# Graph layer: edge messages, segment sums and gated node update

A Trainium2 kernel in Tile, and a series of changes to it. Each change is traced through the code, then its result is given.

The kernel normalises node features, keeps them transposed in `hT_all`, and stores a scaled two-part fp16 product with `w1a` in `A`. Edges are taken in 782 groups of up to four 128-edge tiles, 157 windows in all: source rows come by indirect gather or one by one through `run_jobs`, TensorE forms messages in `pre`, and `seg` sums them into `SEG[k]` with one-hot matrices. A `node(k)` generator carries window sums forward in `TOT` and `DEG` and does the gated update; `step_nodes` advances these generators four times per group, with counted waits, `HOLD` and `FREE`. `tc.manual_schedule()` keeps the order of the code, and Tile adds the waits between engines and gives pool slots at first writes. If a window check sets `flag`, general loops recompute the sums and every output row.

## The inputs

The reference program's inputs, by name, type and shape:

~~~text
x: float32 [12500, 128]
src: int32 [400000]
dst: int32 [400000]
edge_attr_32: float32 [400000, 32]
L0_gnn_w1: float32 [288, 128]
L0_gnn_b1: float32 [128]
L0_gnn_w2: float32 [128, 128]
L0_gnn_b2: float32 [128]
L0_gnn_w_ih: float32 [128, 384]
L0_gnn_b_ih: float32 [384]
L0_gnn_w_hh: float32 [128, 384]
L0_gnn_b_hh: float32 [384]
~~~

## The kernel

This version passes the check below.

~~~python
from contextlib import ExitStack
import concourse.bass as bass
import concourse.tile as tile
from concourse import mybir
from concourse._compat import with_exitstack
from concourse.masks import make_identity
F32 = mybir.dt.float32
F16 = mybir.dt.float16
I32 = mybir.dt.int32
U8 = mybir.dt.uint8
ET = mybir.EngineType
AF = mybir.ActivationFunctionType
ALU = mybir.AluOpType
AX = mybir.AxisListType
N, E, D, DE = 12500, 400000, 128, 32
T = E // 128
SUP = 20
GRP = 4
GPS = SUP // GRP
SUP0 = T % SUP
NS = T // SUP + 1
W = 128 - DE
LAST = N - W
NT = -(-N // 128)
NFULL = N // 128
BAT = (4,) + (8,) * 11 + (NFULL - 92, 1)
RAW = 20
GBUFS = 19
EARLY = 11
PLACE = 8
LOAD = 16
STEP = {"act": 4, "dve": 4, "sp": 2}
SPREAD = {"act": 33, "dve": 45, "sp": 5}
NR = 12672
H_AT = 16512
SCALE = 16.0
FREE, HOLD = -1, -2
@with_exitstack
def tile_gnn(ctx: ExitStack, tc: tile.TileContext, x, src, srcT, dstT, eaT, w1, b1, w2T, b2,
             wih, bih, whh, bhh, out):
    nc = tc.nc
    ctx.enter_context(tc.manual_schedule())
    const = ctx.enter_context(tc.tile_pool(name="const", bufs=1))
    hT_all = const.tile([128, N], F32, name="hT_all")
    h_bytes = hT_all.bitcast(U8)
    gp = ctx.enter_context(tc.tile_pool(name="gp", bufs=GBUFS))
    p2 = ctx.enter_context(tc.tile_pool(name="p2", bufs=2))
    p4 = ctx.enter_context(tc.tile_pool(name="p4", bufs=8))
    p3i = ctx.enter_context(tc.tile_pool(name="p3i", bufs=3))
    early = ExitStack()
    ge = early.enter_context(tc.tile_pool(name="ge", bufs=EARLY, side="right"))
    ps2 = ctx.enter_context(tc.tile_pool(name="ps2", bufs=2, space=bass.MemoryType.PSUM))
    ps1 = ctx.enter_context(tc.tile_pool(name="ps1", bufs=1, space=bass.MemoryType.PSUM))
    dram = ctx.enter_context(tc.tile_pool(name="dram", bufs=1, space=bass.MemoryType.DRAM))
    groups = []
    def tiles(k):
        return (0 if k == 0 else SUP0 + (k - 1) * SUP, SUP0 + k * SUP)
    for k in range(NS):
        t, end = tiles(k)
        while t < end:
            n = min(GRP, end - t)
            groups.append((k, t, n))
            t += n
    NG = len(groups)
    first = {}
    last = {}
    for g, (k, t, n) in enumerate(groups):
        first.setdefault(k, g)
        last[k] = g
    JOBS0 = 2 * EARLY + GBUFS
    BEGIN = {"act": JOBS0, "dve": JOBS0, "sp": 150}
    mode, order = {}, {}
    for m, n in SPREAD.items():
        order[m] = []
    for m, n in SPREAD.items():
        lo = BEGIN[m] + 30
        for i in range(n):
            g = lo + int((i + 0.5) * (NG - 4 - lo) / n)
            while g in mode:
                g += 1
            mode[g] = m
            order[m].append(g)
    CH = PLACE * SUP
    src_i = {}
    def indices(c):
        if c * CH < T:
            n = min(CH, T - c * CH)
            src_i[c] = p3i.tile([128, CH], I32, name="src_i")
            nc.sync.dma_start(src_i[c][:, :n], srcT[:, c * CH:c * CH + n])
    indices(0)
    NPL = -(-NS // PLACE)
    dst_i = {}
    def dst_tile(c):
        if c >= NPL:
            return
        t0, t1 = tiles(c * PLACE)[0], tiles(min(NS, (c + 1) * PLACE) - 1)[1]
        dst_i[c] = p3i.tile([128, PLACE * SUP], I32, name="dst_i", bufs=2)
        nc.sync.dma_start(dst_i[c][:, :t1 - t0], dstT[:, t0:t1])
    ident = const.tile([128, 128], F32, name="ident")
    make_identity(nc, ident)
    unscale = const.tile([128, 128], F16, name="unscale")
    nc.vector.tensor_scalar(unscale, ident, 1.0 / SCALE, None, op0=ALU.mult)
    iota = const.tile([128, W], F16, name="iota")
    nc.gpsimd.iota(iota, pattern=[[1, W]], base=0, channel_multiplier=0,
                   allow_small_or_imprecise_dtypes=True)
    A = dram.tile([N, 2 * D], F16, name="A")
    stats = [dram.tile([NT * 128, 1], F32, name=f"stats{i}") for i in range(2)]
    S = dram.tile([NR, D + 1], F32, name="S")
    G = {}
    def early_group(g):
        return g < EARLY or EARLY + GBUFS <= g < 2 * EARLY + GBUFS
    taker, rings = {}, {True: [], False: []}
    for g in range(NG):
        if g not in mode:
            ring = rings[early_group(g)]
            size = EARLY if early_group(g) else GBUFS
            taker[g] = ring[-size] if len(ring) >= size else -1
            ring.append(g)
    def gather(g):
        if g >= NG:
            return
        if g in mode:
            return
        k, t0, n = groups[g]
        pool = ge if early_group(g) else gp
        G[g] = pool.tile([128, GRP, D], F32, name="G")
        table = x if g < RAW else A
        rows = G[g] if g < RAW else G[g].bitcast(F16)
        for j in range(n):
            c, i = divmod(t0 + j, CH)
            nc.gpsimd.indirect_dma_start(
                out=rows[:, j, :], out_offset=None, in_=table,
                in_offset=bass.IndirectOffsetOnAxis(ap=src_i[c][:, i:i + 1], axis=0))
    for g in range(RAW):
        gather(g)
    w1a = const.tile([128, D], F32, name="w1a")
    nc.scalar.dma_start(w1a, w1[0:128, :])
    eps = const.tile([128, 1], F32, name="eps")
    nc.vector.memset(eps, 1e-5)
    ones = const.tile([1, 128], F32, name="ones")
    nc.vector.memset(ones, 1.0)
    brow = const.tile([33, 512], F32, name="brow")
    nc.vector.memset(brow, 0.0)
    TOT = [const.tile([128, 2 * W], F32, name=f"TOT{i}") for i in range(2)]
    DEG = [const.tile([33, 2 * W], F32, name=f"DEG{i}") for i in range(2)]
    for i in range(2):
        nc.vector.memset(TOT[i], 0.0)
        nc.vector.memset(DEG[i], 0.0)
        nc.vector.memset(DEG[i][32:33, :W], 1.0)
    def bn(pool, xs, P, n):
        b = pool.tile([128, SUP, 6], F32, name="bn")
        mv = pool.tile([128, SUP, 2], F32, name="mv")
        for j in range(n):
            nc.vector.bn_stats(b[:P, j, :], xs(j))
        for j in range(n):
            nc.vector.bn_aggr(mv[:P, j, :], b[:P, j, :])
        return mv
    def bn_sqrt(pool, mv, P, n):
        s = pool.tile([128, SUP], F32, name="s")
        nc.scalar.activation(s[:P, :n], mv[:P, :n, 1], AF.Sqrt, bias=eps[:P, :])
        return mv, s
    def bn_fin(pool, st, mvs, P, n):
        mv, s = mvs
        y = pool.tile([128, SUP], F32, name="y")
        nc.vector.reciprocal(y[:P, :n], s[:P, :n])
        v = pool.tile([128, SUP], F32, name="v")
        nc.vector.tensor_scalar(v[:P, :n], mv[:P, :n, 1], 1e-5, -0.5, op0=ALU.add, op1=ALU.mult)
        nc.vector.tensor_tensor(v[:P, :n], v[:P, :n], y[:P, :n], op=ALU.mult)
        nc.vector.tensor_tensor(v[:P, :n], v[:P, :n], y[:P, :n], op=ALU.mult)
        nc.vector.scalar_tensor_tensor(st[:P, :n, 0], v[:P, :n], 1.5, y[:P, :n],
                                       op0=ALU.add, op1=ALU.mult)
        nc.vector.scalar_tensor_tensor(st[:P, :n, 1], mv[:P, :n, 0], -1.0, st[:P, :n, 0],
                                       op0=ALU.mult, op1=ALU.mult)
    def relu_norm(o, xi, st):
        nc.scalar.activation(o, xi, AF.Relu, bias=st[:, 1:2], scale=st[:, 0:1])
    st_all = const.tile([128, NT, 2], F32, name="st_all")
    nc.vector.memset(st_all[:, NFULL, :], 0.0)
    with tc.tile_pool(name="pp", bufs=3) as pp:
        bats = [(sum(BAT[:b]), n) for b, n in enumerate(BAT)]
        xs = {}
        def PB(b):
            return 128 if bats[b][0] < NFULL else N - NFULL * 128
        def nodes(t, i0, n, P):
            return t[i0 * 128:i0 * 128 + n * P, :].rearrange("(i p) f -> p i f", p=P)
        def load(b):
            if b < len(bats):
                i0, n = bats[b]
                P = PB(b)
                xs[b] = pp.tile([128, 8, D], F32, name="xs", bufs=5)
                nc.sync.dma_start(xs[b][:P, :n, :], nodes(x, i0, n, P))
        mvs, asb = {}, {}
        def stat(b):
            if b < len(bats):
                i0, n = bats[b]
                mvs[b] = bn(pp, lambda j: xs[b][:PB(b), j, :], PB(b), n)
        def sqr(b):
            if b < len(bats):
                mvs[b] = bn_sqrt(pp, mvs[b], PB(b), bats[b][1])
        def fin(b):
            if b < len(bats):
                i0, n = bats[b]
                bn_fin(pp, st_all[:, i0:i0 + n, :], mvs.pop(b), PB(b), n)
        for b in range(5):
            load(b)
        w1b = const.tile([128, D], F32, name="w1b")
        nc.sync.dma_start(w1b, w1[128:256, :])
        wih_s = const.tile([128, 3 * D], F32, name="wih_s")
        nc.sync.dma_start(wih_s, wih)
        whh_s = const.tile([128, 3 * D], F32, name="whh_s")
        nc.sync.dma_start(whh_s, whh)
        w2T_s = const.tile([128, D], F32, name="w2T_s")
        nc.sync.dma_start(w2T_s, w2T)
        b2_s = const.tile([128, 1], F32, name="b2_s")
        nc.sync.dma_start(b2_s, b2.rearrange("(f o) -> f o", o=1))
        rows = const.tile([1, 6 * D + D], F32, name="rows")
        nc.sync.dma_start(rows[:, 0:384], bih.rearrange("(o f) -> o f", o=1))
        nc.sync.dma_start(rows[:, 384:768], bhh.rearrange("(o f) -> o f", o=1))
        nc.sync.dma_start(rows[:, 768:896], b1.rearrange("(o f) -> o f", o=1))
        RW = []
        for i in range(3):
            r = const.tile([128, D], F32, name=f"RW{i}")
            nc.sync.dma_start(r[W:128, :], w1[256:288, :])
            RW.append(r)
        indices(1)
        base_d = const.tile([1, NS - 1], I32, name="base_d")
        nc.sync.dma_start(base_d, dstT[0:1, SUP0::SUP])
        dst_tile(0)
        stat(0)
        sqr(0)
        fin(0)
        stat(1)
        sqr(1)
        chunks = [(b, c) for b, (i0, n) in enumerate(bats) for c in range(0, n, 4)]
        def chunk(q):
            b, c = chunks[q]
            i0, n = bats[b]
            return b, i0, c, min(n, c + 4), PB(b), (i0 + c) * 128
        pts, pas = {}, {}
        NC = len(chunks)
        for q in range(NC + 3):
            if q < NC:
                b, i0, c, e, P, n0 = chunk(q)
                if c == 0:
                    stat(b + 2)
                    fin(b + 1)
            if 1 <= q <= NC:
                b, i0, c, e, P, n0 = chunk(q - 1)
                pts[q - 1] = ps2.tile([128, 512], F32, name="oh")
                for j in range(c, e):
                    nc.tensor.transpose(pts[q - 1][:, (j - c) * P:(j - c + 1) * P],
                                        xs[b][:P, j, :], ident[:P, :P])
                if e == bats[b][1]:
                    load(b + 5)
            if q >= 3:
                b, i0, c, e, P, n0 = chunk(q - 3)
                if c == 0:
                    asb[b] = pp.tile([128, 8, 2 * D], F16, name="asb", bufs=2)
                hi, lo = asb[b][:P, c:e, :D], asb[b][:P, c:e, D:]
                pa = pas.pop(q - 3)[:P, :e - c, :]
                nc.scalar.activation(hi, pa, AF.Copy, scale=SCALE)
            if q < NC:
                b, i0, c, e, P, n0 = chunk(q)
                for j in range(c, e):
                    relu_norm(xs[b][:P, j, :], xs[b][:P, j, :], st_all[:P, i0 + j, :])
                if e == bats[b][1]:
                    sqr(b + 2)
            if 1 <= q <= NC:
                b, i0, c, e, P, n0 = chunk(q - 1)
                copy = nc.scalar.copy if q % 4 == 0 else nc.vector.tensor_copy
                copy(hT_all[:, n0:n0 + (e - c) * P], pts.pop(q - 1)[:, :(e - c) * P])
            if q >= 3:
                b, i0, c, e, P, n0 = chunk(q - 3)
                nc.vector.scalar_tensor_tensor(lo, pa, SCALE, hi, op0=ALU.mult,
                                               op1=ALU.subtract)
                if e == bats[b][1]:
                    nc.sync.dma_start(nodes(A, i0, e, P), asb[b][:P, :e, :])
            if 2 <= q <= NC + 1:
                b, i0, c, e, P, n0 = chunk(q - 2)
                pas[q - 2] = ps2.tile([128, GRP, D], F32, name="pre")
                for j in range(c, e):
                    nc.tensor.matmul(pas[q - 2][:P, j - c, :],
                                     hT_all[:, n0 + (j - c) * P:n0 + (j - c + 1) * P], w1a,
                                     start=True, stop=True)
        pt = ps2.tile([128, 512], F32, name="oh")
        stT = pp.tile([NT, 2, 128], F32, name="stT", bufs=1)
        for i in range(2):
            nc.tensor.transpose(pt[:NT, i * 128:(i + 1) * 128], st_all[:, :, i], ident)
        nc.vector.tensor_copy(stT.rearrange("i c p -> i (c p)"), pt[:NT, :256])
        for i in range(2):
            nc.sync.dma_start(stats[i].rearrange("(i p) o -> i (p o)", p=128), stT[:, i, :])
    p3 = ctx.enter_context(tc.tile_pool(name="p3", bufs=3, reuse_waits="tile"))
    base_f = const.tile([1, NS], F32, name="base_f")
    nc.vector.tensor_copy(base_f[:, 1:], base_d)
    nc.vector.memset(base_f[:, 0:1], 0.0)
    nc.vector.tensor_scalar(base_f, base_f, float(LAST), 0.0, op0=ALU.min, op1=ALU.max)
    base_i = const.tile([1, NS], I32, name="base_i")
    nc.vector.tensor_copy(base_i, base_f)
    base_b = const.tile([128, NS], F32, name="base_b")
    pm = ps1.tile([128, 512], F32, name="misc")
    nc.tensor.matmul(pm[:, :NS], ones, base_f, start=True, stop=True)
    nc.vector.tensor_copy(base_b, pm[:, :NS])
    dloc = const.tile([128, T], F16, name="dloc")
    lim = const.tile([128, 2, NPL], F32, name="lim")
    def place(c):
        if c >= NPL:
            return
        k0, k1 = c * PLACE, min(NS, (c + 1) * PLACE)
        t0, t1 = tiles(k0)[0], tiles(k1 - 1)[1]
        df = p2.tile([128, PLACE * SUP], F32, name="dst_f")
        nc.vector.tensor_copy(df[:, :t1 - t0], dst_i.pop(c)[:, :t1 - t0])
        if k0 == 0:
            nc.vector.tensor_copy(dloc[:, :SUP0], df[:, :SUP0])
        kb = max(k0, 1)
        tb = tiles(kb)[0]
        nc.vector.tensor_tensor(
            dloc[:, tb:t1].rearrange("p (k t) -> p k t", t=SUP),
            df[:, tb - t0:t1 - t0].rearrange("p (k t) -> p k t", t=SUP),
            base_b[:, kb:k1, None].to_broadcast([128, k1 - kb, SUP]), op=ALU.subtract)
        nc.vector.tensor_reduce(lim[:, 0, c:c + 1], dloc[:, t0:t1], AX.X, ALU.max)
        nc.vector.tensor_reduce(lim[:, 1, c:c + 1], dloc[:, t0:t1], AX.X, ALU.min)
    place(0)
    dst_tile(1)
    b1b = const.tile([128, D], F32, name="b1b")
    pm = ps1.tile([128, 512], F32, name="nd")
    nc.tensor.matmul(pm[:, :D], ones, rows[:, 768:896], start=True, stop=True)
    nc.vector.tensor_copy(b1b, pm[:, :D])
    w2ih = const.tile([128, 3 * D], F32, name="w2ih")
    delta_r = const.tile([1, NS - 1], F32, name="delta_r")
    delta_c = const.tile([1, NS - 1], F32, name="delta_c")
    delta_i = const.tile([1, NS - 1], I32, name="delta_i")
    def node_setup():
        nc.vector.tensor_tensor(delta_r, base_f[:, 1:], base_f[:, :-1], op=ALU.subtract)
        nc.vector.tensor_scalar(delta_c, delta_r, float(W), 0.0, op0=ALU.min, op1=ALU.max)
        nc.vector.tensor_copy(delta_i, delta_c)
        pm = ps1.tile([128, 512], F32, name="nd")
        nc.tensor.matmul(pm[:, :384], w2T_s, wih_s, start=True, stop=True)
        nc.vector.tensor_copy(w2ih, pm[:, :384])
        pm = ps1.tile([128, 512], F32, name="misc")
        nc.tensor.matmul(pm[0:1, :384], b2_s, wih_s, start=True, stop=True)
        nc.vector.tensor_copy(brow[0:1, :384], pm[0:1, :384])
        nc.vector.tensor_tensor(rows[:, 0:256], rows[:, 0:256], rows[:, 384:640], op=ALU.add)
        nc.vector.tensor_copy(brow[32:33, 0:384], rows[:, 0:384])
        nc.vector.tensor_copy(brow[32:33, 384:512], rows[:, 640:768])
    flag = const.tile([1, 1], I32, name="flag")
    def check_windows():
        m = const.tile([128, 2], F32, name="lim1")
        nc.vector.tensor_reduce(m[:, 0:1], lim[:, 0, :], AX.X, ALU.max)
        nc.vector.tensor_reduce(m[:, 1:2], lim[:, 1, :], AX.X, ALU.min)
        bad = const.tile([128, 2], F32, name="bad")
        nc.vector.tensor_scalar(bad[:, 0:1], m[:, 0:1], float(W - 1), None, op0=ALU.is_gt)
        nc.vector.tensor_scalar(bad[:, 1:2], m[:, 1:2], 0.0, None, op0=ALU.is_lt)
        one = const.tile([128, 1], F32, name="one")
        nc.vector.tensor_tensor(one, bad[:, 0:1], bad[:, 1:2], op=ALU.max)
        pm = ps1.tile([128, 512], F32, name="misc")
        nc.tensor.transpose(pm[0:1, :128], one, ident)
        f = const.tile([1, 4], F32, name="flags")
        nc.vector.tensor_reduce(f[:, 0:1], pm[0:1, :128], AX.X, ALU.max)
        nc.vector.tensor_tensor(delta_r, delta_r, delta_c, op=ALU.not_equal)
        nc.vector.tensor_reduce(f[:, 1:2], delta_r, AX.X, ALU.max)
        nc.vector.tensor_scalar(f[:, 2:3], base_f[:, NS - 1:NS], float(LAST), None,
                                op0=ALU.not_equal)
        nc.vector.tensor_reduce(f[:, 3:4], f[:, 0:3], AX.X, ALU.max)
        nc.vector.tensor_copy(flag, f[:, 3:4])
    Ls, xw, sw, hw, hwT, regs, dcol, OH, RT, HE, SEG = ({} for _ in range(11))
    def fetch(k):
        if k >= NS:
            return
        t0, t1 = tiles(k)
        Ls[k] = p3.tile([128, SUP * 128], F32, name="L", bufs=2)
        nc.sync.dma_start(Ls[k][W:128, :(t1 - t0) * 128], eaT[:, t0 * 128:t1 * 128])
    def fetch_window(k):
        if k >= NS:
            return
        b = nc.sync.value_load(base_i[0:1, k:k + 1], min_val=0, max_val=LAST)
        regs[k] = b
        xw[k] = p4.tile([W, D], F32, name="xw")
        nc.sync.dma_start(xw[k], x[bass.ds(b, W), :])
        sw[k] = p4.tile([W, 2], F32, name="sw")
        for i in range(2):
            nc.sync.dma_start(sw[k][:, i:i + 1], stats[i][bass.ds(b, W), :])
        dcol[k] = p4.tile([W, GPS], F32, name="dcol")
    def window(k):
        if k >= NS:
            return
        hw[k] = p4.tile([W, D], F32, name="hw")
        relu_norm(hw[k], xw[k], sw[k])
        yield
        pm = ps1.tile([128, 512], F32, name="misc")
        nc.tensor.transpose(pm[:, :W], hw[k], ident[:W, :W])
        yield
        hwT[k] = p4.tile([128, W], F32, name="hwT")
        nc.scalar.copy(hwT[k], pm[:, :W])
        yield
        pm = ps1.tile([128, 512], F32, name="misc")
        nc.tensor.matmul(pm[:W, :D], hwT[k], w1b, start=True, stop=True)
        yield
        nc.vector.tensor_tensor(RW[k % 3][:W, :], pm[:W, :D], b1b[:W, :], op=ALU.add)
    def onehot(g):
        if g >= NG:
            return
        k, t0, n = groups[g]
        OH[g] = gp.tile([128, GRP, W], F32, name="OH", bufs=7)
        nc.vector.tensor_tensor(
            OH[g][:, :n, :], dloc[:, t0:t0 + n, None].to_broadcast([128, n, W]),
            iota[:, None, :].to_broadcast([128, n, W]), op=ALU.is_equal)
    def raw_h(g):
        if g < RAW:
            for j in range(groups[g][2]):
                relu_norm(G[g][:, j, :], G[g][:, j, :], HE[g][:, j, :])
    def raw_stats(g):
        if g < RAW:
            n = groups[g][2]
            HE[g] = bn_sqrt(p2, bn(p2, lambda j: G[g][:, j, :], 128, n), 128, n)
    def raw_fin(g):
        if g < RAW:
            n = groups[g][2]
            st = p2.tile([128, GRP, 2], F32, name="st_raw", bufs=4)
            bn_fin(p2, st[:, :n, :], HE[g], 128, n)
            HE[g] = st
    PT, PP = {}, {}
    def flip(g):
        if g >= NG:
            return
        k, t0, n = groups[g]
        PT[g] = ps2.tile([128, 512], F32, name="oh")
        for j in range(n):
            nc.tensor.transpose(PT[g][:W, j * 128:(j + 1) * 128], OH[g][:, j, :], ident)
    def unflip(g):
        if g >= NG:
            return
        k, t0, n = groups[g]
        c0 = (t0 - tiles(k)[0]) * 128
        nc.scalar.activation(Ls[k][:W, c0:c0 + n * 128], PT.pop(g)[:W, :n * 128], AF.Copy,
                             accum_out=dcol[k][:, g - first[k]:g - first[k] + 1])
        if g < RAW:
            pt = ps1.tile([128, 512], F32, name="misc")
            for j in range(n):
                nc.tensor.transpose(pt[:, j * 128:(j + 1) * 128], G[g][:, j, :], ident)
            hT = p3.tile([128, 512], F32, name="hTe", bufs=2)
            nc.vector.tensor_copy(hT[:, :n * 128], pt[:, :n * 128])
            HE[g] = hT
    def pre(g):
        if g >= NG:
            return
        k, t0, n = groups[g]
        c0 = (t0 - tiles(k)[0]) * 128
        PP[g] = ps2.tile([128, GRP, D], F32, name="pre")
        rows = g not in HE
        if rows:
            parts = G.pop(g).bitcast(F16)
            for i in range(2):
                nc.tensor.matmul(PP[g][:, :n, :], unscale, parts[:, :n, i * D:(i + 1) * D],
                                 start=i == 0, stop=False)
        for j in range(n):
            nc.tensor.matmul(PP[g][:, j, :], Ls[k][:, c0 + j * 128:c0 + (j + 1) * 128],
                             RW[k % 3], start=not rows, stop=rows and j == n - 1)
            if not rows:
                nc.tensor.matmul(PP[g][:, j, :], HE[g][:, j * 128:(j + 1) * 128], w1a,
                                 start=False, stop=True)
    def relu(g):
        if g >= NG:
            return
        n = groups[g][2]
        RT[g] = p3.tile([128, GRP, D], F32, name="R", bufs=3)
        nc.scalar.activation(RT[g][:, :n, :], PP.pop(g)[:, :n, :], AF.Relu)
        G.pop(g, None)
        HE.pop(g, None)
    def seg(g):
        k, t0, n = groups[g]
        if g == first[k]:
            SEG[k] = ps2.tile([128, 512], F32, name="seg")
        for j in range(n):
            nc.tensor.matmul(SEG[k][:, :W], RT[g][:, j, :], OH[g][:, j, :],
                             start=(g == first[k] and j == 0), stop=(g == last[k] and j == n - 1))
        RT.pop(g)
        OH.pop(g)
    def carry(k, pm):
        cur, prv = TOT[k % 2], TOT[(k + 1) % 2]
        dcur, dprv = DEG[k % 2], DEG[(k + 1) % 2]
        if k == 0:
            nc.vector.tensor_copy(cur[:, :W], SEG[k][:, :W])
            nc.vector.tensor_copy(dcur[0:1, :W], pm[0:1, :W])
        else:
            d = nc.vector.value_load(delta_i[0:1, k - 1:k], min_val=0, max_val=W)
            nc.vector.tensor_tensor(cur[:, :W], SEG[k][:, :W], prv[:, bass.ds(d, W)], op=ALU.add)
            nc.vector.tensor_tensor(dcur[0:1, :W], pm[0:1, :W], dprv[0:1, bass.ds(d, W)],
                                    op=ALU.add)
    def gates_mm(pn, S, dg, hT):
        nc.tensor.matmul(pn[:W, :], dg, brow, start=True, stop=False)
        yield
        nc.tensor.matmul(pn[:W, 0:256], hT, whh_s[:, 0:256], start=False, stop=False)
        nc.tensor.matmul(pn[:W, 384:512], hT, whh_s[:, 256:384], start=False, stop=False)
        yield
        nc.tensor.matmul(pn[:W, 0:384], S, w2ih, start=False, stop=True)
    def gates(pn, h, xi):
        rz = p2.tile([W, 256], F32, name="rz")
        nc.scalar.activation(rz, pn[:W, 0:256], AF.Sigmoid)
        yield 3
        t = p2.tile([W, D], F32, name="t")
        nc.vector.tensor_tensor(t, rz[:, 0:128], pn[:W, 384:512], op=ALU.mult)
        yield 1
        nc.vector.tensor_tensor(t, t, pn[:W, 256:384], op=ALU.add)
        yield FREE
        yield 2
        nn = p2.tile([W, D], F32, name="nn")
        nc.scalar.activation(nn, t, AF.Tanh)
        yield 3
        d = p2.tile([W, D], F32, name="d")
        nc.vector.tensor_tensor(d, h, nn, op=ALU.subtract)
        o = p2.tile([W, D], F32, name="o")
        nc.vector.tensor_tensor(o, xi, nn, op=ALU.add)
        yield 1
        nc.vector.tensor_tensor(d, d, rz[:, 128:256], op=ALU.mult)
        yield 1
        nc.vector.tensor_tensor(o, o, d, op=ALU.add)
        yield o
    def node(k):
        ng = last[k] - first[k] + 1
        ds1 = p2.tile([W, 1], F32, name="ds1")
        nc.vector.tensor_reduce(ds1, dcol[k][:, :ng], AX.X, ALU.add)
        yield 2
        pn = ps1.tile([128, 512], F32, name="nd")
        nc.tensor.matmul(pn[0:1, :W], ds1, ident[:W, :W], start=True, stop=True)
        yield 2
        carry(k, pn)
        yield 2
        yield HOLD
        pn = ps1.tile([128, 512], F32, name="nd")
        for _ in gates_mm(pn, TOT[k % 2][:, :W], DEG[k % 2][:, :W], hwT[k]):
            yield 1
        yield 3
        for o in gates(pn, hw[k], xw[k]):
            yield o if isinstance(o, int) else 0
        nc.sync.dma_start(out[bass.ds(regs[k], W), :], o)
    pj = []
    late = ExitStack()
    by_hand = [g for m in ("act", "dve", "sp") for g in order[m]]
    NJ = len(by_hand)
    at = const.tile([NJ, GRP * 128], I32, name="at")
    def job_indices(r):
        t0 = groups[by_hand[r]][1]
        nc.sync.dma_start(at[r:r + 1, :], src[t0 * 128:(t0 + GRP) * 128].rearrange(
            "(o e) -> o e", o=1))
    def one_by_one(m, g):
        k, t0, n = groups[g]
        et = {"act": ET.Activation, "dve": ET.DVE, "sp": ET.SP}[m]
        r = by_hand.index(g)
        if m == "sp":
            G[g] = pj[0].tile([128, GRP, D], F32, name="G_sp")
            rows = G[g].bitcast(F16)
        else:
            HE[g] = pj[0].tile([128, GRP * 128], F32, name=f"HE_{m}")
            he = HE[g].bitcast(U8)
        for e0 in range(0, n * 128, LOAD):
            low, high = (0, N - 1) if m == "sp" else (H_AT, H_AT + 4 * (N - 1))
            _, vals = nc.values_load_multi_w_load_instructions(
                at[r:r + 1, e0:e0 + LOAD], engines=[et], min_val=low, max_val=high,
                skip_runtime_bounds_check_because="src holds numbers of nodes")
            for i, v in enumerate(vals):
                e = e0 + i
                if m == "act":
                    nc.scalar.copy(he[:, e * 4:e * 4 + 4], h_bytes[:, bass.ds(v - H_AT, 4)])
                elif m == "dve":
                    nc.vector.tensor_reduce(he[:, e * 4:e * 4 + 4],
                                            h_bytes[:, bass.ds(v - H_AT, 4), None],
                                            AX.X, ALU.max)
                else:
                    nc.sync.dma_start(rows[e % 128:e % 128 + 1, e // 128, :],
                                      A[bass.ds(v, 1), :])
                if i % STEP[m] == STEP[m] - 1:
                    yield
    jobs = {}
    for m, gl in order.items():
        start = BEGIN[m]
        for g in gl:
            end = g - (8 if m == "sp" else 4)
            jobs.setdefault(start, []).append((m, g, end - start))
            start = end
    live = {}
    PH = 4
    def run_jobs(g, phase):
        if g == JOBS0 and phase == 0:
            early.close()
            pj.append(late.enter_context(tc.tile_pool(name="pj", bufs=2, side="right")))
        if phase == 0:
            for m, q, span in jobs.get(g, ()):
                steps = groups[q][2] * 128 // STEP[m]
                live[m] = [one_by_one(m, q), g, span, steps, 0]
        for m, job in list(live.items()):
            it, start, span, steps, done = job
            want = -(-steps * ((g - start) * PH + phase + 1) // (span * PH))
            while job[4] < want:
                job[4] += 1
                if next(it, "end") == "end":
                    del live[m]
                    break
    asked = [RAW]
    def gathers(g):
        while asked[0] < NG and (asked[0] in mode or taker[asked[0]] < g + 2):
            gather(asked[0])
            asked[0] += 1
    def run(it):
        for _ in it:
            pass
    gathers(0)
    fetch_window(0)
    fetch(0)
    fetch_window(1)
    fetch(1)
    fetch_window(2)
    run(window(0))
    run(window(1))
    for g in range(6):
        if g < 5:
            onehot(g)
        raw_stats(g)
        if g >= 1:
            raw_fin(g - 1)
            raw_h(g - 1)
        if 4 <= g:
            pre(g - 4)
        if 1 <= g < 5:
            flip(g - 1)
        if 2 <= g < 5:
            unflip(g - 2)
    relu(0)
    nodes_left = []
    windows_left = []
    def step_nodes(g):
        late_by = len(nodes_left) - 2
        ahead = 0
        for q in list(nodes_left):
            it, wait, free = q
            if wait == HOLD:
                wait = HOLD if g < RAW - 6 or ahead else 0
            elif wait > 1 and late_by <= 0:
                wait -= 1
            else:
                wait = next(it, None)
                if wait is None:
                    nodes_left.remove(q)
                elif wait == FREE:
                    q[2], wait = True, 0
            q[1] = wait
            if not q[2]:
                ahead += 1
                if wait != HOLD or ahead == 2:
                    break
    for g in range(NG):
        k, t0, n = groups[g]
        j = g - first[k]
        gathers(g)
        if j == 0:
            if k == 1:
                fetch(2)
            fetch_window(k + 3)
            if k:
                windows_left.append(window(k + 1))
                nodes_left.append([node(k - 1), 0, False])
        if j == 3:
            fetch(k + 2)
        if j == 0 and k % PLACE == 1:
            indices(k // PLACE + 2)
        if j == 0 and k % PLACE == 3:
            place(k // PLACE + 1)
            dst_tile(k // PLACE + 2)
        if g == NG - 40:
            check_windows()
        for r in range(3 * g, min(3 * g + 3, NJ)):
            job_indices(r)
        if g == JOBS0 - 2:
            cols = at[:NJ - len(order["sp"]), :]
            nc.vector.tensor_scalar(cols, cols, 4.0, float(H_AT), op0=ALU.mult, op1=ALU.add)
        def step(left):
            if next(left[0], "end") == "end":
                left.pop(0)
        def other(phase):
            run_jobs(g, phase)
            if windows_left and phase % 2 == 0:
                step(windows_left)
            step_nodes(g)
        other(0)
        raw_fin(g + 5)
        raw_stats(g + 6)
        onehot(g + 5)
        flip(g + 4)
        raw_h(g + 5)
        other(1)
        unflip(g + 3)
        pre(g + 2)
        other(2)
        relu(g + 1)
        seg(g)
        if g == 0:
            node_setup()
        other(3)
    nodes_left.append([node(NS - 1), 0, False])
    for it, _, _ in nodes_left:
        run(it)
    late.close()
    fb = ctx.enter_context(tc.tile_pool(name="fb", bufs=1, side="right"))
    def general_setup():
        z = fb.tile([128, 11 * (D + 1)], F32, name="z")
        nc.vector.memset(z, 0.0)
        Sv = S.rearrange("(p r) f -> p (r f)", p=128)
        for i in range(9):
            nc.sync.dma_start(Sv[:, i * 11 * (D + 1):(i + 1) * 11 * (D + 1)], z)
        low = fb.tile([128, 128], F32, name="low")
        nc.gpsimd.iota(low, pattern=[[-1, 128]], base=0, channel_multiplier=1,
                       allow_small_or_imprecise_dtypes=True)
        nc.vector.tensor_scalar(low, low, 0.0, None, op0=ALU.is_gt)
        spare = fb.tile([128, 1], F32, name="spare")
        nc.gpsimd.iota(spare, pattern=[[1, 1]], base=N, channel_multiplier=1,
                       allow_small_or_imprecise_dtypes=True)
        return low, spare
    def rows_of(o, table, idx):
        nc.gpsimd.indirect_dma_start(
            out=o, out_offset=None, in_=table,
            in_offset=bass.IndirectOffsetOnAxis(ap=idx[:, 0:1], axis=0))
    def general_edges(i, low, spare):
        isrc = fb.tile([128, 1], I32, name="isrc")
        nc.sync.dma_start(isrc, srcT[:, bass.ds(i, 1)])
        idst = fb.tile([128, 1], I32, name="idst")
        nc.sync.dma_start(idst, dstT[:, bass.ds(i, 1)])
        ea = fb.tile([128, 128], F32, name="ea")
        nc.sync.dma_start(ea[W:128, :], eaT[:, bass.ds(i * 128, 128)])
        parts = fb.tile([128, 2 * D], F16, name="parts")
        rows_of(parts, A, isrc)
        xd = fb.tile([128, D], F32, name="xd")
        rows_of(xd, x, idst)
        sd = [fb.tile([128, 1], F32, name=f"sd{i}") for i in range(2)]
        for i in range(2):
            rows_of(sd[i], stats[i], idst)
        nc.scalar.activation(xd, xd, AF.Relu, bias=sd[1], scale=sd[0])
        pm = ps1.tile([128, 512], F32, name="misc")
        nc.tensor.transpose(pm[:, :D], xd, ident)
        hT = fb.tile([128, D], F32, name="hT")
        nc.vector.tensor_copy(hT, pm[:, :D])
        pn = ps1.tile([128, 512], F32, name="nd")
        nc.tensor.matmul(pn[:, :D], hT, w1b, start=True, stop=False)
        nc.tensor.matmul(pn[:, :D], ea[W:128, :], RW[0][W:128, :], start=False, stop=True)
        R = fb.tile([128, D + 1], F32, name="R1")
        ag = fb.tile([128, D], F32, name="ag")
        nc.vector.tensor_tensor(ag, parts[:, :D], parts[:, D:], op=ALU.add)
        nc.vector.scalar_tensor_tensor(ag, ag, 1.0 / SCALE, b1b, op0=ALU.mult, op1=ALU.add)
        nc.vector.tensor_tensor(ag, ag, pn[:, :D], op=ALU.add)
        nc.scalar.activation(R[:, :D], ag, AF.Relu)
        nc.vector.memset(R[:, D:D + 1], 1.0)
        df = fb.tile([128, 1], F32, name="df")
        nc.vector.tensor_copy(df, idst)
        dw = fb.tile([128, 128], F32, name="dw")
        nc.vector.tensor_copy(dw, df.to_broadcast([128, 128]))
        pm = ps1.tile([128, 512], F32, name="misc")
        nc.tensor.transpose(pm[:, :128], dw, ident)
        M = fb.tile([128, 128], F32, name="M")
        nc.vector.tensor_tensor(M, pm[:, :128], dw, op=ALU.is_equal)
        pn = ps1.tile([128, 512], F32, name="nd")
        nc.tensor.matmul(pn[:, :D + 1], M, R, start=True, stop=True)
        nc.vector.tensor_tensor(M, M, low, op=ALU.mult)
        cnt = fb.tile([128, 1], F32, name="cnt")
        nc.vector.tensor_reduce(cnt, M, AX.X, ALU.max)
        mv = fb.tile([128, 1], F32, name="mv1")
        nc.vector.tensor_tensor(mv, spare, df, op=ALU.subtract)
        nc.vector.tensor_tensor(mv, mv, cnt, op=ALU.mult)
        nc.vector.tensor_tensor(mv, mv, df, op=ALU.add)
        ito = fb.tile([128, 1], I32, name="ito")
        nc.vector.tensor_copy(ito, mv)
        sg = fb.tile([128, D + 1], F32, name="sg")
        rows_of(sg, S, idst)
        nc.vector.tensor_tensor(sg, sg, pn[:, :D + 1], op=ALU.add)
        nc.gpsimd.indirect_dma_start(
            out=S, out_offset=bass.IndirectOffsetOnAxis(ap=ito[:, 0:1], axis=0),
            in_=sg, in_offset=None)
    def general_nodes(sl):
        xn = fb.tile([W, D], F32, name="xn")
        nc.sync.dma_start(xn, x[sl, :])
        sn = fb.tile([W, 2], F32, name="sn")
        for i in range(2):
            nc.sync.dma_start(sn[:, i:i + 1], stats[i][sl, :])
        Sn = fb.tile([W, D + 1], F32, name="Sn")
        nc.sync.dma_start(Sn, S[sl, :])
        h = fb.tile([W, D], F32, name="hn")
        relu_norm(h, xn, sn)
        pm = ps1.tile([128, 512], F32, name="misc")
        nc.tensor.transpose(pm[:, 0:W], h, ident[:W, :W])
        nc.tensor.transpose(pm[:, 128:128 + W], Sn[:, :D], ident[:W, :W])
        nc.tensor.transpose(pm[0:1, 256:256 + W], Sn[:, D:D + 1], ident[:W, :W])
        hT = fb.tile([128, W], F32, name="hnT")
        nc.vector.tensor_copy(hT, pm[:, 0:W])
        ST = fb.tile([128, W], F32, name="SnT")
        nc.vector.tensor_copy(ST, pm[:, 128:128 + W])
        nc.vector.tensor_copy(DEG[0][0:1, :W], pm[0:1, 256:256 + W])
        pn = ps1.tile([128, 512], F32, name="nd")
        for _ in gates_mm(pn, ST, DEG[0][:, :W], hT):
            pass
        for o in gates(pn, h, xn):
            pass
        nc.sync.dma_start(out[sl, :], o)
    f = nc.values_load(flag[0:1, 0:1], min_val=0, max_val=1)
    with tc.If(f == 1):
        consts = general_setup()
        with tc.For_i(0, T, 1) as i:
            general_edges(i, *consts)
        with tc.For_i(0, N // W, 1) as i:
            general_nodes(bass.ds(i * W, W))
        general_nodes(slice(LAST, N))
_OUTS = [((12500, 128), 'float32')]
def kernel(**inputs):
    import numpy as _np
    import concourse.bacc as _bacc
    import concourse.tile as _tile
    from concourse import mybir as _mybir
    from concourse.bass_utils import run_bass_kernel_spmd as _run
    a = {k: _np.asarray(v) for k, v in inputs.items()}
    ins = {
        "x": a["x"],
        "src": a["src"],
        "srcT": a["src"].reshape(T, 128).T,
        "dstT": a["dst"].reshape(T, 128).T,
        "eaT": a["edge_attr_32"].T,
        "w1": a["L0_gnn_w1"],
        "b1": a["L0_gnn_b1"],
        "w2T": a["L0_gnn_w2"].T,
        "b2": a["L0_gnn_b2"],
        "wih": a["L0_gnn_w_ih"],
        "bih": a["L0_gnn_b_ih"],
        "whh": a["L0_gnn_w_hh"],
        "bhh": a["L0_gnn_b_hh"],
    }
    nc = _bacc.Bacc("TRN2", target_bir_lowering=False, num_devices=1)
    arrays, args = {}, []
    for name, v in ins.items():
        v = _np.ascontiguousarray(v)
        arrays[f"in_{name}"] = v
        args.append(nc.dram_tensor(f"in_{name}", v.shape, _mybir.dt.from_np(v.dtype),
                                   kind="ExternalInput").ap())
    for i, (shape, dtype) in enumerate(_OUTS):
        dt = _mybir.dt.from_np(_np.dtype(dtype))
        args.append(nc.dram_tensor(f"out_{i}", shape, dt, kind="ExternalOutput").ap())
    with _tile.TileContext(nc) as tc:
        tile_gnn(tc, *args)
    r = _run(nc, [arrays], core_ids=[0])
    return r.results[0]["out_0"]
~~~

## The check

Each version is built for the chip and then run in the instruction-level simulator with its race detector on. The run must end, and the outputs must be finite and agree with the reference within bounds. A version can fail by a data race (a PSUM bank conflict among them), a semaphore race, a deadlock, NaN or inf, wrong values, a read of memory that it has not written, or a refusal by the build. The simulator fills memory that was never written with NaN and refuses most reads of bytes that still belong to an earlier tile. Tile gives a tile its slot at its first write; tiles of one tag take their slots in the order in which the code first writes them, while other ready work may be reordered; a deadlock over slots is found when the kernel is built.

## Change 1, to the kernel above

~~~diff
--- before.py
+++ after.py
@@ -361,7 +361,7 @@
                                 op0=ALU.not_equal)
         nc.vector.tensor_reduce(f[:, 3:4], f[:, 0:3], AX.X, ALU.max)
         nc.vector.tensor_copy(flag, f[:, 3:4])
-    Ls, xw, sw, hw, hwT, regs, dcol, OH, RT, HE, SEG = ({} for _ in range(11))
+    Ls, xw, hT, regs, dcol, OH, RT, HE, SEG = ({} for _ in range(9))
     def fetch(k):
         if k >= NS:
             return
@@ -375,24 +375,16 @@
         regs[k] = b
         xw[k] = p4.tile([W, D], F32, name="xw")
         nc.sync.dma_start(xw[k], x[bass.ds(b, W), :])
-        sw[k] = p4.tile([W, 2], F32, name="sw")
-        for i in range(2):
-            nc.sync.dma_start(sw[k][:, i:i + 1], stats[i][bass.ds(b, W), :])
         dcol[k] = p4.tile([W, GPS], F32, name="dcol")
     def window(k):
         if k >= NS:
             return
-        hw[k] = p4.tile([W, D], F32, name="hw")
-        relu_norm(hw[k], xw[k], sw[k])
+        b = nc.scalar.value_load(base_i[0:1, k:k + 1], min_val=0, max_val=LAST)
+        hT[k] = p4.tile([128, W], F32, name="hT")
+        nc.scalar.copy(hT[k], hT_all[:, bass.ds(b, W)])
         yield
         pm = ps1.tile([128, 512], F32, name="misc")
-        nc.tensor.transpose(pm[:, :W], hw[k], ident[:W, :W])
-        yield
-        hwT[k] = p4.tile([128, W], F32, name="hwT")
-        nc.scalar.copy(hwT[k], pm[:, :W])
-        yield
-        pm = ps1.tile([128, 512], F32, name="misc")
-        nc.tensor.matmul(pm[:W, :D], hwT[k], w1b, start=True, stop=True)
+        nc.tensor.matmul(pm[:W, :D], hT[k], w1b, start=True, stop=True)
         yield
         nc.vector.tensor_tensor(RW[k % 3][:W, :], pm[:W, :D], b1b[:W, :], op=ALU.add)
     def onehot(g):
@@ -492,7 +484,7 @@
         nc.tensor.matmul(pn[:W, 384:512], hT, whh_s[:, 256:384], start=False, stop=False)
         yield
         nc.tensor.matmul(pn[:W, 0:384], S, w2ih, start=False, stop=True)
-    def gates(pn, h, xi):
+    def gates(pn, xi, hT=None, h=None):
         rz = p2.tile([W, 256], F32, name="rz")
         nc.scalar.activation(rz, pn[:W, 0:256], AF.Sigmoid)
         yield 3
@@ -500,13 +492,16 @@
         nc.vector.tensor_tensor(t, rz[:, 0:128], pn[:W, 384:512], op=ALU.mult)
         yield 1
         nc.vector.tensor_tensor(t, t, pn[:W, 256:384], op=ALU.add)
-        yield FREE
-        yield 2
+        yield 1
+        if h is None:
+            h = pn[:W, 256:384]
+            nc.tensor.transpose(h, hT, ident)
         nn = p2.tile([W, D], F32, name="nn")
         nc.scalar.activation(nn, t, AF.Tanh)
         yield 3
         d = p2.tile([W, D], F32, name="d")
         nc.vector.tensor_tensor(d, h, nn, op=ALU.subtract)
+        yield FREE
         o = p2.tile([W, D], F32, name="o")
         nc.vector.tensor_tensor(o, xi, nn, op=ALU.add)
         yield 1
@@ -526,10 +521,10 @@
         yield 2
         yield HOLD
         pn = ps1.tile([128, 512], F32, name="nd")
-        for _ in gates_mm(pn, TOT[k % 2][:, :W], DEG[k % 2][:, :W], hwT[k]):
+        for _ in gates_mm(pn, TOT[k % 2][:, :W], DEG[k % 2][:, :W], hT[k]):
             yield 1
         yield 3
-        for o in gates(pn, hw[k], xw[k]):
+        for o in gates(pn, xw[k], hT=hT[k]):
             yield o if isinstance(o, int) else 0
         nc.sync.dma_start(out[bass.ds(regs[k], W), :], o)
     pj = []
@@ -793,7 +788,7 @@
         pn = ps1.tile([128, 512], F32, name="nd")
         for _ in gates_mm(pn, ST, DEG[0][:, :W], hT):
             pass
-        for o in gates(pn, h, xn):
+        for o in gates(pn, xn, h=h):
             pass
         nc.sync.dma_start(out[sl, :], o)
     f = nc.values_load(flag[0:1, 0:1], min_val=0, max_val=1)
~~~

The change takes each window's transposed features from `hT_all` with a ScalarE copy, and `gates` transposes `hT` back into `pn[:W, 256:384]`, with `FREE` moved after `d`. Two things are to be checked: whether `carry(k)` still reads `SEG[k]` in code order before `seg` first writes `SEG[k + 2]`, and whether every read of `pn[:W, 256:384]` as a gate term precedes the transpose into it.

Number the calls of `step_nodes` as 4g + phase. `node(k)` is queued at call 20k + 8, and `seg` first writes `SEG[k + 2]` in iteration 5k + 7, after call 20k + 30. `HOLD` lasts until iteration `RAW - 6` = 14, so at call 56 nodes 0 and 1 are held and `node(2)` has not begun. Three queued nodes drop the waits. `node(0)` needs calls 57 to 64 to reach `FREE`, which now follows `d`, and `node(1)` calls 65 to 72. `node(2)` therefore issues `ds1` in call 72, but `seg(17)` stands after call 70.

The 2 `seg` slots hold `SEG[2]` and `SEG[3]`. `seg(17)` waits for `carry(2)`'s read of `SEG[2]`, which stands on VectorE behind `node(1)`'s `d` of call 72; `d` reads the transpose of call 71, and that transpose stands behind `seg(17)` on TensorE, where matmuls start in program order (the Trainium skill, "PSUM — Partial Sum Buffer"). `pre(20)` stands behind it too, so group 50's gather finds all 19 `gp` slots held, by groups 20 to 29 and 41 to 49.

The addition into `t` reads `pn[:W, 256:384]` one yield before the transpose, so that place holds. The slot circle stays closed.

Verdict: it deadlocks.

Result: the version deadlocked.

~~~text
DeadlockException: Deadlock detected!
Tile G_3130 (needed by I-3133, InstDMACopy from kernel.py::131) is waiting for a slot of tag 'G' (without tag= or offset=, a tile's tag is its name) of pool 'gp' (bufs=19); all of that tag's slots are held by G_1284, G_1297, G_1310, G_1323, G_1336, G_1349, G_1362, G_1375, G_1388, G_1401, G_2498, G_2571, G_2642, G_2746, G_2818, G_2882, G_2938, G_2995, G_3069.
Tile seg_3061 (needed by I-3062, InstMatmult from kernel.py::465) is waiting for a slot of tag 'seg' (without tag= or offset=, a tile's tag is its name) of pool 'ps2' (bufs=2); all of that tag's slots are held by seg_2339, seg_2741.
If the tiles on a line above must be live at the same time, raise bufs= for their tag or give some of them another tag.
  line 835, in kernel: with _tile.TileContext(nc) as tc:
~~~

## Change 2, to the kernel above

~~~diff
--- before.py
+++ after.py
@@ -361,7 +361,7 @@
                                 op0=ALU.not_equal)
         nc.vector.tensor_reduce(f[:, 3:4], f[:, 0:3], AX.X, ALU.max)
         nc.vector.tensor_copy(flag, f[:, 3:4])
-    Ls, xw, sw, hw, hwT, regs, dcol, OH, RT, HE, SEG = ({} for _ in range(11))
+    Ls, xw, hT, regs, dcol, OH, RT, HE, SEG = ({} for _ in range(9))
     def fetch(k):
         if k >= NS:
             return
@@ -375,24 +375,16 @@
         regs[k] = b
         xw[k] = p4.tile([W, D], F32, name="xw")
         nc.sync.dma_start(xw[k], x[bass.ds(b, W), :])
-        sw[k] = p4.tile([W, 2], F32, name="sw")
-        for i in range(2):
-            nc.sync.dma_start(sw[k][:, i:i + 1], stats[i][bass.ds(b, W), :])
         dcol[k] = p4.tile([W, GPS], F32, name="dcol")
     def window(k):
         if k >= NS:
             return
-        hw[k] = p4.tile([W, D], F32, name="hw")
-        relu_norm(hw[k], xw[k], sw[k])
+        b = nc.scalar.value_load(base_i[0:1, k:k + 1], min_val=0, max_val=LAST)
+        hT[k] = p4.tile([128, W], F32, name="hT")
+        nc.scalar.copy(hT[k], hT_all[:, bass.ds(b, W)])
         yield
         pm = ps1.tile([128, 512], F32, name="misc")
-        nc.tensor.transpose(pm[:, :W], hw[k], ident[:W, :W])
-        yield
-        hwT[k] = p4.tile([128, W], F32, name="hwT")
-        nc.scalar.copy(hwT[k], pm[:, :W])
-        yield
-        pm = ps1.tile([128, 512], F32, name="misc")
-        nc.tensor.matmul(pm[:W, :D], hwT[k], w1b, start=True, stop=True)
+        nc.tensor.matmul(pm[:W, :D], hT[k], w1b, start=True, stop=True)
         yield
         nc.vector.tensor_tensor(RW[k % 3][:W, :], pm[:W, :D], b1b[:W, :], op=ALU.add)
     def onehot(g):
@@ -492,7 +484,7 @@
         nc.tensor.matmul(pn[:W, 384:512], hT, whh_s[:, 256:384], start=False, stop=False)
         yield
         nc.tensor.matmul(pn[:W, 0:384], S, w2ih, start=False, stop=True)
-    def gates(pn, h, xi):
+    def gates(pn, xi, hT=None, h=None):
         rz = p2.tile([W, 256], F32, name="rz")
         nc.scalar.activation(rz, pn[:W, 0:256], AF.Sigmoid)
         yield 3
@@ -500,13 +492,16 @@
         nc.vector.tensor_tensor(t, rz[:, 0:128], pn[:W, 384:512], op=ALU.mult)
         yield 1
         nc.vector.tensor_tensor(t, t, pn[:W, 256:384], op=ALU.add)
-        yield FREE
         yield 2
+        if h is None:
+            h = pn[:W, 256:384]
+            nc.tensor.transpose(h, hT, ident)
         nn = p2.tile([W, D], F32, name="nn")
         nc.scalar.activation(nn, t, AF.Tanh)
-        yield 3
+        yield 2
         d = p2.tile([W, D], F32, name="d")
         nc.vector.tensor_tensor(d, h, nn, op=ALU.subtract)
+        yield FREE
         o = p2.tile([W, D], F32, name="o")
         nc.vector.tensor_tensor(o, xi, nn, op=ALU.add)
         yield 1
@@ -518,7 +513,7 @@
         ng = last[k] - first[k] + 1
         ds1 = p2.tile([W, 1], F32, name="ds1")
         nc.vector.tensor_reduce(ds1, dcol[k][:, :ng], AX.X, ALU.add)
-        yield 2
+        yield 1
         pn = ps1.tile([128, 512], F32, name="nd")
         nc.tensor.matmul(pn[0:1, :W], ds1, ident[:W, :W], start=True, stop=True)
         yield 2
@@ -526,10 +521,10 @@
         yield 2
         yield HOLD
         pn = ps1.tile([128, 512], F32, name="nd")
-        for _ in gates_mm(pn, TOT[k % 2][:, :W], DEG[k % 2][:, :W], hwT[k]):
+        for _ in gates_mm(pn, TOT[k % 2][:, :W], DEG[k % 2][:, :W], hT[k]):
             yield 1
-        yield 3
-        for o in gates(pn, hw[k], xw[k]):
+        yield 2
+        for o in gates(pn, xw[k], hT=hT[k]):
             yield o if isinstance(o, int) else 0
         nc.sync.dma_start(out[bass.ds(regs[k], W), :], o)
     pj = []
@@ -678,7 +673,8 @@
             run_jobs(g, phase)
             if windows_left and phase % 2 == 0:
                 step(windows_left)
-            step_nodes(g)
+            for _ in range(max(1, 2 * len(nodes_left) - 3)):
+                step_nodes(g)
         other(0)
         raw_fin(g + 5)
         raw_stats(g + 6)
@@ -793,7 +789,7 @@
         pn = ps1.tile([128, 512], F32, name="nd")
         for _ in gates_mm(pn, ST, DEG[0][:, :W], hT):
             pass
-        for o in gates(pn, h, xn):
+        for o in gates(pn, xn, h=h):
             pass
         nc.sync.dma_start(out[sl, :], o)
     f = nc.values_load(flag[0:1, 0:1], min_val=0, max_val=1)
~~~

The change takes window features from `hT_all`, transposes `hT` back inside `gates`, moves `FREE`, shortens some waits and calls `step_nodes` repeatedly when nodes queue up. Two things are to be checked: whether each `nd` tile has had its last read in code order before the next node writes its own, and whether `carry(k)` precedes the first write of `SEG[k + 2]` throughout the loop.

A node writes two `nd` tiles into the one slot of `ps1`. `carry` reads the first before `yield HOLD`. The second is last read by `nc.vector.tensor_tensor(d, h, nn, op=ALU.subtract)`, and `yield FREE` follows it. `step_nodes` breaks at the first node that is not free, unless it is held. During the long hold `node(1)` passes its own `carry` by call 31; from iteration 14 a hold lasts one step, in which the successor issues only `ds1`. No `nd` tile is written while an older one has a read to come.

Count calls of `other` as 4g + phase. `node(k)` is queued at 20k + 8, and `SEG[k + 2]` is first written after 20k + 30. From call 56 three nodes give 2 * 3 - 3 = 3 steps a call without waits: `node(0)` is free in call 58, `node(1)` in 66, and `carry(2)` falls in 68, before `seg(17)` after 70. `carry(3)` falls in 83, with 90 allowed. With waits a node takes 19 steps from `ds1` to `FREE`, fewer than the 20 calls between nodes, so the lag shrinks and the order holds throughout.

Verdict: it passes the check.

Result: the version passed the check.

## Change 3, on top of change 2

~~~diff
--- before.py
+++ after.py
@@ -30,7 +30,7 @@
 PLACE = 8
 LOAD = 16
 STEP = {"act": 4, "dve": 4, "sp": 2}
-SPREAD = {"act": 33, "dve": 45, "sp": 5}
+SPREAD = {"act": 34, "dve": 46, "sp": 6}
 NR = 12672
 H_AT = 16512
 SCALE = 16.0
~~~

The change raises `SPREAD`, so one more group per engine is collected row by row instead of by indirect gather. Two things are to be checked: whether each `G_sp`, `HE_act` and `HE_dve` slot has been read by `pre` before the job two places later writes it, and whether every job's row of `at` is loaded, and scaled where needed, before that job reads it.

Each of the tags `HE_act`, `HE_dve` and `G_sp` has 2 slots in `pj`. A job for group g ends at g - 4, or g - 8 on SP, with its last copy in the iteration before; `pre(g)` reads it in iteration g - 2. The job two places later starts where the next one ends. The spacing is 707/34 = 20.8 on ScalarE, 707/46 = 15.4 on VectorE and 598/6 = 99.7 on SP, and `while g in mode` moves a VectorE group by at most 1 and an SP group by at most 2. The gaps are at least 20, 14 and 97, so the overwriting job starts no earlier than g + 16, g + 10 and g + 89. Each slot has been read by then.

`NJ` is 34 + 46 + 6 = 86. `job_indices` loads three rows an iteration and ends in iteration 28. Iteration `JOBS0 - 2` = 39 scales rows 0 to 79, which `by_hand` gives to ScalarE and VectorE; rows 80 to 85 stay node numbers, as `A[bass.ds(v, 1), :]` needs. Jobs start at iteration 41, and on SP at 150, so every row is ready.

Verdict: it passes the check.

Result: the version passed the check.

## Change 4, on top of change 3

~~~diff
--- before.py
+++ after.py
@@ -492,13 +492,13 @@
         nc.vector.tensor_tensor(t, rz[:, 0:128], pn[:W, 384:512], op=ALU.mult)
         yield 1
         nc.vector.tensor_tensor(t, t, pn[:W, 256:384], op=ALU.add)
-        yield 2
+        yield 1
         if h is None:
             h = pn[:W, 256:384]
             nc.tensor.transpose(h, hT, ident)
         nn = p2.tile([W, D], F32, name="nn")
         nc.scalar.activation(nn, t, AF.Tanh)
-        yield 2
+        yield 3
         d = p2.tile([W, D], F32, name="d")
         nc.vector.tensor_tensor(d, h, nn, op=ALU.subtract)
         yield FREE
@@ -513,7 +513,7 @@
         ng = last[k] - first[k] + 1
         ds1 = p2.tile([W, 1], F32, name="ds1")
         nc.vector.tensor_reduce(ds1, dcol[k][:, :ng], AX.X, ALU.add)
-        yield 1
+        yield 2
         pn = ps1.tile([128, 512], F32, name="nd")
         nc.tensor.matmul(pn[0:1, :W], ds1, ident[:W, :W], start=True, stop=True)
         yield 2
@@ -523,7 +523,7 @@
         pn = ps1.tile([128, 512], F32, name="nd")
         for _ in gates_mm(pn, TOT[k % 2][:, :W], DEG[k % 2][:, :W], hT[k]):
             yield 1
-        yield 2
+        yield 3
         for o in gates(pn, xw[k], hT=hT[k]):
             yield o if isinstance(o, int) else 0
         nc.sync.dma_start(out[bass.ds(regs[k], W), :], o)
~~~

The change lengthens three waits of a node and shortens one, keeping the repeated `step_nodes` calls. Two things are to be checked: whether the repeated calls keep the node backlog short enough that `carry(k)` comes before the first write of `SEG[k + 2]`, and whether `xw[k]`, `hT[k]` and `dcol[k]` have their last reads before their `p4` slots are taken again.

Number the calls of `other` as 4g + phase: `node(k)` is queued at 20k + 8 and `SEG[k + 2]` is first written after 20k + 30. `HOLD` ends at call 56 with three nodes queued, which gives 2 * 3 - 3 = 3 steps a call and no waits. `node(0)` is free in call 58 and `node(1)` in 66, where `node(2)` issues `ds1`. In call 68 `node(3)` makes three again, and the second step is `carry(2)`, ahead of `seg(17)` after call 70. Later the successor's `ds1` shares the step in which a node reaches `HOLD`, and one `HOLD` follows another after 20 calls. `carry(k)` falls in call 20k + 26 for k from 3 on, four calls inside the limit.

Each `p4` tag has 8 slots. `xw[k + 8]` is written from call 20k + 88, `hT[k + 8]` from 20k + 128 and `dcol[k + 8]` after 20k + 137. From k = 3 a node reads `dcol[k]` in call 20k + 8, transposes `hT[k]` in 20k + 40 and reads `xw[k]` in 20k + 44; the first three read `xw` in calls 59, 67 and 84. Every slot is read before it is retaken.

Verdict: it passes the check.

Result: the version passed the check.

## Change 5, to the kernel above

~~~diff
--- before.py
+++ after.py
@@ -518,7 +518,7 @@
         ng = last[k] - first[k] + 1
         ds1 = p2.tile([W, 1], F32, name="ds1")
         nc.vector.tensor_reduce(ds1, dcol[k][:, :ng], AX.X, ALU.add)
-        yield 2
+        yield 1
         pn = ps1.tile([128, 512], F32, name="nd")
         nc.tensor.matmul(pn[0:1, :W], ds1, ident[:W, :W], start=True, stop=True)
         yield 2
~~~

The change shortens the wait between a node's `ds1` reduction and the matmul that transposes it from two steps to one. Two things are to be checked: whether that matmul's `nd` tile is first written only after the previous node's last read of its own `nd` tile, and whether `carry` still finds `SEG[k]` complete and the `TOT` and `DEG` buffers it overwrites no longer needed.

The previous node last reads its second `nd` tile in `nc.vector.tensor_tensor(t, t, pn[:W, 256:384], op=ALU.add)`, directly before `yield FREE`; `d` reads `hw[k]` instead. `step_nodes` breaks at a node that is neither free nor held. A held node's first `nd` tile has been read by `carry` and its second not yet written; from iteration 14 a hold lasts one call, in which the successor issues only `ds1`. The shorter wait cannot move the matmul ahead of that read.

Number the calls 4g + phase. `seg(last[k])` runs in iteration 5k + 1 and `node(k)` is queued at call 20k + 8, iteration 5k + 2, so `SEG[k]` is complete. Its slot is wanted after call 20k + 30. At call 56 three nodes are queued and waits drop: `node(0)` is free in call 62, `node(1)` in 68, and `node(2)` takes calls 68, 69 and 70, so `carry(2)` precedes `seg(17)`. `carry(3)` falls in 84, with 90 allowed, and 16 calls a node fit into 20. `carry(k)` runs with `node(k - 1)` held or free, so `node(k - 2)` is past its `gates_mm` and `carry(k - 1)` is done, the two readers of the `TOT` and `DEG` overwritten.

Verdict: it passes the check.

Result: the version passed the check.

## Change 6, on top of change 2

~~~diff
--- before.py
+++ after.py
@@ -379,10 +379,8 @@
     def window(k):
         if k >= NS:
             return
-        b = nc.scalar.value_load(base_i[0:1, k:k + 1], min_val=0, max_val=LAST)
-        hT[k] = p4.tile([128, W], F32, name="hT")
-        nc.scalar.copy(hT[k], hT_all[:, bass.ds(b, W)])
-        yield
+        b = nc.tensor.value_load(base_i[0:1, k:k + 1], min_val=0, max_val=LAST)
+        hT[k] = hT_all[:, bass.ds(b, W)]
         pm = ps1.tile([128, 512], F32, name="misc")
         nc.tensor.matmul(pm[:W, :D], hT[k], w1b, start=True, stop=True)
         yield
@@ -492,13 +490,13 @@
         nc.vector.tensor_tensor(t, rz[:, 0:128], pn[:W, 384:512], op=ALU.mult)
         yield 1
         nc.vector.tensor_tensor(t, t, pn[:W, 256:384], op=ALU.add)
-        yield 2
+        yield 1
         if h is None:
             h = pn[:W, 256:384]
             nc.tensor.transpose(h, hT, ident)
         nn = p2.tile([W, D], F32, name="nn")
         nc.scalar.activation(nn, t, AF.Tanh)
-        yield 2
+        yield 3
         d = p2.tile([W, D], F32, name="d")
         nc.vector.tensor_tensor(d, h, nn, op=ALU.subtract)
         yield FREE
@@ -513,7 +511,7 @@
         ng = last[k] - first[k] + 1
         ds1 = p2.tile([W, 1], F32, name="ds1")
         nc.vector.tensor_reduce(ds1, dcol[k][:, :ng], AX.X, ALU.add)
-        yield 1
+        yield 2
         pn = ps1.tile([128, 512], F32, name="nd")
         nc.tensor.matmul(pn[0:1, :W], ds1, ident[:W, :W], start=True, stop=True)
         yield 2
@@ -523,7 +521,7 @@
         pn = ps1.tile([128, 512], F32, name="nd")
         for _ in gates_mm(pn, TOT[k % 2][:, :W], DEG[k % 2][:, :W], hT[k]):
             yield 1
-        yield 2
+        yield 3
         for o in gates(pn, xw[k], hT=hT[k]):
             yield o if isinstance(o, int) else 0
         nc.sync.dma_start(out[bass.ds(regs[k], W), :], o)
@@ -673,8 +671,7 @@
             run_jobs(g, phase)
             if windows_left and phase % 2 == 0:
                 step(windows_left)
-            for _ in range(max(1, 2 * len(nodes_left) - 3)):
-                step_nodes(g)
+            step_nodes(g)
         other(0)
         raw_fin(g + 5)
         raw_stats(g + 6)
~~~

The change lets TensorE read `hT_all` at a register offset instead of a copied `hT`, alters four node waits and calls `step_nodes` once per phase. Two things are to be checked: whether `carry(k)` comes in code order before `seg` first writes `SEG[k + 2]` for every `k`, and whether the register behind `hT[k]` remains valid until `gates` transposes it.

Number the calls of `step_nodes` as 4g + phase. `SEG[4]` is first written by `seg(17)`, after call 70. `node(0)` is held until call 56, and `node(1)` until `node(0)` is free. With three nodes queued the waits drop, yet one step a call brings `node(0)` to `FREE` in call 64 and `node(1)` in 72, where `node(2)` issues `ds1`. Its matmul and `carry(2)` stand behind `seg(17)`, which needs the slot of `SEG[2]`, one of 2. That order is a fault.

Each `window(k)` makes its own `b`, and no line rewrites it before `gates` transposes `hT[k]`, so validity is not what decides.

A third place comes sooner. `run(window(0))` stands ahead of the group loop, and its matmul takes `hT[k]`, a slice of the `F32` tile `hT_all` at `bass.ds(b, W)`, as `lhsT`, the stationary operand (the Trainium skill, "TensorE: Matmul & The Clock Gate"). A float32 matmul loads its weights itself and takes their address only as a constant, never from a register. The refusal falls while `window(0)` is traced; slots are handed out when the `TileContext` closes, so the `seg` circle is never reached.

Verdict: the build refuses it.

Result: the version was refused by the build.

~~~text
AssertionError: a register-held lhsT / LDWEIGHTS address is not supported with float32 operands
  line 834, in kernel: tile_gnn(tc, *args)
  line 604, in tile_gnn: run(window(0))
  line 596, in run: for _ in it:
  line 385, in window: nc.tensor.matmul(pm[:W, :D], hT[k], w1b, start=True, stop=True)
~~~
